# A change to a kernel

A Trainium2 kernel in raw Bass. Each change is traced through the code before it is run; then its result is given, and at the end why.

## The inputs

From the reference program:

~~~python
kernel_name = 'mk_cond_seq_d4_seqx_r4_2608f1'
~~~

The reference program's inputs, by name, type and shape:

~~~text
x: float32 [32, 64, 256]
cond_1024: float32 [32, 256]
mask_BxS_bf0: bool [32, 64]
L0_cond_w_adaln1: float32 [512, 256]
L0_cond_b_adaln1: float32 [512]
L0_cond_w_adaln2: float32 [512, 256]
L0_cond_b_adaln2: float32 [512]
L0_cond_wq: float32 [256, 256]
L0_cond_bq: float32 [256]
L0_cond_wk: float32 [256, 256]
L0_cond_bk: float32 [256]
L0_cond_wv: float32 [256, 256]
L0_cond_bv: float32 [256]
L0_cond_wo: float32 [256, 256]
L0_cond_bo: float32 [256]
L0_cond_w1: float32 [1024, 256]
L0_cond_b1: float32 [1024]
L0_cond_w2: float32 [256, 1024]
L0_cond_b2: float32 [256]
L1_cond_norm1_w: float32 [256]
L1_cond_norm1_b: float32 [256]
L1_cond_norm2_w: float32 [256]
L1_cond_norm2_b: float32 [256]
L1_cond_adaln1_W: float32 [256, 768]
L1_cond_adaln1_b: float32 [768]
L1_cond_adaln2_W: float32 [256, 768]
L1_cond_adaln2_b: float32 [768]
L1_cond_in_proj_W: float32 [256, 1024]
L1_cond_conv_w: float32 [512, 1, 4]
L1_cond_conv_b: float32 [512]
L1_cond_x_proj_W: float32 [512, 80]
L1_cond_dt_proj_W: float32 [16, 512]
L1_cond_dt_proj_b: float32 [512]
L1_cond_A_log: float32 [512, 32]
L1_cond_Dp: float32 [512]
L1_cond_out_proj_W: float32 [512, 256]
L1_cond_w1: float32 [256, 384]
L1_cond_w2: float32 [256, 384]
L1_cond_w3: float32 [384, 256]
L2_cond_Wqkv: float32 [256, 768]
L2_cond_Wproj: float32 [256, 256]
L2_cond_bproj: float32 [256]
L2_cond_W1: float32 [256, 1024]
L2_cond_b1: float32 [1024]
L2_cond_W2: float32 [1024, 256]
L2_cond_b2: float32 [256]
L2_cond_g1: float32 [256]
L2_cond_be1: float32 [256]
L2_cond_g2: float32 [256]
L2_cond_be2: float32 [256]
L2_cond_Wada: float32 [256, 1536]
L2_cond_bada: float32 [1536]
L3_cond_adaln_mamba_w: float32 [256, 768]
L3_cond_adaln_mamba_b: float32 [768]
L3_cond_adaln_mlp_w: float32 [256, 768]
L3_cond_adaln_mlp_b: float32 [768]
L3_cond_mlp_w1: float32 [256, 512]
L3_cond_mlp_w2: float32 [256, 512]
L3_cond_mlp_w3: float32 [512, 256]
L3_cond_fwd_in_w: float32 [256, 1024]
L3_cond_fwd_xproj_w: float32 [512, 640]
L3_cond_fwd_dt_bias: float32 [512]
L3_cond_fwd_A_log: float32 [512, 64]
L3_cond_fwd_D: float32 [512]
L3_cond_fwd_out_w: float32 [512, 256]
L3_cond_bwd_in_w: float32 [256, 1024]
L3_cond_bwd_xproj_w: float32 [512, 640]
L3_cond_bwd_dt_bias: float32 [512]
L3_cond_bwd_A_log: float32 [512, 64]
L3_cond_bwd_D: float32 [512]
L3_cond_bwd_out_w: float32 [512, 256]
~~~

## The kernel

This version passes the check below. Parts that the changes do not touch are left out, as marked.

~~~python
from contextlib import ExitStack
import numpy as np
import concourse.bass as bass
from concourse import mybir
P = 128
D = 256
KC = D // P
BATCH, SEQ = 32, 64
TOKENS = BATCH * SEQ
T = 512
NBLK = TOKENS // T
BB = T // SEQ
PAIRS = BB // 2
TT = T // P
HEADS, HD = 16, 16
HPC = P // HD
MLP = 1024
DI = 512
DC = DI // P
UN = 4
CREDIT = 16
# ... lines 22 to 39 left out
SITES = [
# ... lines 41 to 53 left out
SCALE, SHIFT, GATE = range(3)
ATTN = {
    0: dict(bq="L0_cond_bq", bk="L0_cond_bk", bv="L0_cond_bv", bo="L0_cond_bo",
            b1="L0_cond_b1", b2="L0_cond_b2", gated=False),
    2: dict(bq=None, bk=None, bv=None, bo="L2_cond_bproj", b1="L2_cond_b1", b2="L2_cond_b2", gated=True),
}
MAMBA = {
    1: dict(states=32, conv=True, hidden=3, dirs=("", ""), rank=16),
    3: dict(states=64, conv=False, hidden=4, dirs=("fwd_", "bwd_"), rank=None),
}
class Steps:
    def __init__(self, semaphore, names):
        self.semaphore, self.names, self.next = semaphore, names, 0
        self.place = {n: i + 1 for i, n in enumerate(names)}
        assert len(self.place) == len(names)
    def sem(self, name):
        assert self.names[self.next] == name, (self.names[self.next], name)
        self.next += 1
        return self.semaphore
    def count(self, block, name):
# ... lines 74 to 123 stand in the diff
        dve += [f"glu{j}"]
    pe += ["down0", "down1"]
    dve += ["end0", "end1"]
    return pe, act, dve, []
def build(nc, a, out):
    f32, bf16, u8 = mybir.dt.float32, mybir.dt.bfloat16, mybir.dt.uint8
    ALU, ACT, AX = mybir.AluOpType, mybir.ActivationFunctionType, mybir.AxisListType
    ds = bass.ds
    ctx = ExitStack()
    with ctx:
        def sb(name, shape, dt=f32):
            return ctx.enter_context(nc.sbuf_tensor(name, shape, dt))
        def sem(name):
            return ctx.enter_context(nc.semaphore(name))
        X = sb("x_stream", [P, KC, TOKENS])
        MOD = sb("modulation", [P, len(SITES), 3, KC, BATCH])
        VEC = sb("vectors", [P, NVEC])
        ZERO = sb("zero_col", [P, 1])
        EPSC = sb("eps_col", [P, 1])
        ONEC = sb("one_col", [P, 1])
# ... lines 144 to 146 left out
        MEAN = sb("mean_weights", [P, P])
        HMASK = sb("head_mask", [P, HPC])
        CAUSAL = sb("causal_add", [P, SEQ])
        KEYADD = sb("key_mask_add", [P, BATCH // 2, SEQ])
# ... lines 151 to 158 left out
        WC = sb("weights_c", [P, 15360])
        WORK = sb("work", [P, 21504])
        PS = ctx.enter_context(nc.psum_tensor("psum", [P, 8, T], f32))
        def region(base, at, *dims):
            n = int(np.prod(dims))
            v = base[:, at:at + n]
            if len(dims) == 1:
                return v
# ... lines 167 to 173 stand in the diff
        VBD = WORK[:, 7168:9216].rearrange("p (b h r d) -> p b h r d", b=BB, h=HEADS // 2, r=2)
        S = region(WORK, 9216, 2, HEADS, SEQ)
        PT = region(WORK, 11264, 2, HEADS // 2, P)
        AO = region(WORK, 13312, KC, T)
        G = region(WORK, 14336, MLP // P, T)
# ... lines 179 to 184 stand in the diff
        DT = region(WORK, 5120, DC, T)
        DTXT = region(WORK, 7168, TT, DI)
        UT = region(WORK, 9216, 2, TT, DI)
        DA = region(WORK, 13312, DC, T)
        HB = region(WORK, 15360, DC, T)
        PR = region(WORK, 17408, DC, T)
# ... lines 191 to 200 stand in the diff
        XPRE = region(WC, 6656, DC, T)
        YS = region(WC, 8704, DC, T)
        DTR = region(WC, 10752, T)
        mx = sb("row_max", [P, HEADS])
        sm = sb("row_sum", [P, HEADS])
        mx2 = sb("row_max2", [P, HEADS])
        WQKVO = region(WA, 0, KC, 4 * D)
# ... lines 208 to 214 stand in the diff
                   out=region(WC, o + 5120, DC, D)) for o in (0, 6144)]
        WM3 = dict(w1=region(WC, 12288, KC, 512), w2=region(WC, 13312, KC, 512), w3=region(WC, 14336, 4, D))
# ... lines 217 to 223 left out
        def vec(name, c):
            return ZERO[:, 0:1] if name is None else VEC[:, VCOL[name] + c:VCOL[name] + c + 1]
# ... lines 226 to 228 left out
        cond_silu_ready = sem("cond_silu_ready")
        mods_psum = sem("mods_psum")
# ... lines 231 to 236 stand in the diff
            steps.append({e: Steps(sem(f"{e}_steps{l}"), n)
                          for e, n in zip(("pe", "act", "dve", "pool"), lists)})
# ... lines 239 to 252 left out
        def _(sp):
            def load(dst, src, s):
                sp.dma_start(dst, src).then_inc(s, 16)
# ... lines 256 to 271 left out
                load(X[:, :, b * T:(b + 1) * T], a["x_t"].rearrange(kp, p=P)[:, :, b * T:(b + 1) * T], dma_x)
            for i, n in enumerate(("wq", "wk", "wv", "wo")):
# ... lines 274 to 287 stand in the diff
            sp.wait_ge(steps[0]["dve"].semaphore, steps[0]["dve"].before(NBLK))
# ... lines 289 to 312 left out
        def _(pe):
# ... lines 314 to 330 left out
            for l in range(4):
# ... lines 332 to 334 left out
                if l in MAMBA:
                    for n in ("input_ready", "c_psum", "sum_done"):
                        pe.sem_inc(scan_sems[l][n], CREDIT)
                pe.wait_ge(dma_w[l], 16 * NW[l])
                if l == 0:
# ... lines 340 to 371 stand in the diff
                                       [WQKVO[:, k, o:o + P] for k in range(KC)], hs, KC)
# ... lines 373 to 428 left out
                        for c in range(KC):
# ... lines 430 to 458 stand in the diff
                        if cfg["conv"]:
                            after("act", f"xs{d}")
# ... lines 461 to 500 stand in the diff
                            pe.wait_ge(ss["c_ready"], run + n - 1)
# ... lines 502 to 533 left out
                        with pe.Fori(0, N // UN - 1) as i:
# ... lines 535 to 552 stand in the diff
                               [m["w3"][:, k, c * P:(c + 1) * P] for k in range(cfg["hidden"])],
                               [GLU[:, k, :] for k in range(cfg["hidden"])], cfg["hidden"])
# ... lines 555 to 563 stand in the diff
            for l in range(4):
                st = steps[l]
                mine = st["act"]
                act.sem_inc(mine.semaphore, 1)
                if l in MAMBA:
# ... lines 569 to 588 stand in the diff
                                  bias=vec(cfg["b" + n], c)).then_inc(mine.sem(f"{n}{c}"), 1)
# ... lines 590 to 601 left out
                        for p in range(PAIRS):
# ... lines 603 to 607 left out
                            f(PT[:, p % 2, :, :], PS[:, 4:6, :].rearrange("p a (h n) -> p (a h) n", n=P),
                              ACT.Copy).then_inc(mine.sem(f"pt{p}"), 1)
                            after("pe", f"av{p}")
                            for c in range(KC):
# ... lines 612 to 618 stand in the diff
                              bias=vec(cfg["b1"], j)).then_inc(mine.sem(f"gelu{j}"), 1)
# ... lines 620 to 627 stand in the diff
                            for j in range(2 * DC):
                                after("pe", f"in{d}_{j}")
                                if j >= DC:
                                    f(Z[:, j - DC, :], PS[:, j - DC, :], ACT.Silu).then_inc(mine.sem(f"in{d}_{j}"), 1)
                                elif cfg["conv"]:
                                    f(XPRE[:, j, :], PS[:, 4 + j, :], ACT.Copy).then_inc(mine.sem(f"in{d}_{j}"), 1)
# ... lines 634 to 662 stand in the diff
                                n = i * UN + k
                                act.wait_ge(ss["input_ready"], runc + n * DC - DC)
                                for t in range(2):
                                    f(UT[:, k % 2, t, :], DTXT[:, t, :], ACT.Copy,
                                      scale=BT[:, t, ds(n, 1)]).then_inc(ss["scaled_act"], 1)
                                for j in range(DC):
                                    act.wait_ge(ss["state_ready"], runc + n * DC + (j + 1 - DC))
                                    seqs = DA[:, j, :].rearrange("p (b s) -> p b s", s=SEQ)
                                    dts = DT[:, j, :].rearrange("p (b s) -> p b s", s=SEQ)
                                    f(seqs[:, :, lo:lo + SEQ - 1], dts[:, :, lo:lo + SEQ - 1], ACT.Exp,
                                      scale=decay[:, j, ds(n, 1)]).then_inc(ss["decay_ready"], 1)
                                    if j == 0:
# ... lines 675 to 681 stand in the diff
        @block.vector
        def _(dve):
# ... lines 684 to 710 left out
            for i, s in enumerate(SITES):
                if s["norm"]:
# ... lines 713 to 720 left out
                    dve.drain()
            v.tensor_copy(ZERO[:, :], ZERO[:, :]).then_inc(mods_ready, 1)
# ... lines 723 to 759 stand in the diff
                                                   op0=ALU.add, op1=ALU.add).then_inc(mine.sem(name), 1)
                            return
                        v.scalar_tensor_tensor(out=seqs(tmp), in0=seqs(PS[:, bank, :]), scalar=bias,
                                               in1=mod(site, GATE, c), op0=ALU.add, op1=ALU.mult)
                        dve.drain()
                        v.tensor_tensor(xblk(c), xblk(c), tmp, ALU.add).then_inc(mine.sem(name), 1)
                        dve.drain()
# ... lines 767 to 773 stand in the diff
                                after("pe", f"tr{p - 2}")
                            add = KEYADD[:, ds(b * PAIRS + p, 1), :] if l == 0 else CAUSAL[:, :].unsqueeze(1)
# ... lines 776 to 800 left out
                            normalise(p)
# ... lines 802 to 808 stand in the diff
                        dve.drain()
# ... lines 810 to 816 stand in the diff
                        skip = "L1_cond_Dp" if l == 1 else f"L3_cond_{pre}D"
# ... lines 818 to 827 stand in the diff
                                    if shift == 0:
# ... lines 829 to 831 left out
                                    if d == 1:
# ... lines 833 to 841 stand in the diff
                            v.tensor_copy(C3[0:32, g, :], c[0:32, :])
                            v.tensor_copy(TMPB, c)
                            dve.drain()
                            v.tensor_tensor(R1, c, TMPB, ALU.subtract)
                            dve.drain()
                            v.tensor_copy(C3[32:64, g, :], R1[32:64, :])
# ... lines 848 to 868 stand in the diff
                            for t in range(2, TT):
# ... lines 870 to 885 left out
                            states(i * UN, False)
# ... lines 887 to 911 stand in the diff
                        v.tensor_tensor(GLU[:, j, :], SG[:, j, :], PS[:, 2 * j + 1, :],
                                        ALU.mult).then_inc(mine.sem(f"glu{j}"), 1)
# ... lines 914 to 918 left out
        def _(pool):
# ... lines 920 to 922 left out
            for r in range(2):
                g.affine_select(out=CAUSAL[64 * r:64 * r + 64, :], in_=CAUSAL[64 * r:64 * r + 64, :],
                                compare_op=ALU.is_ge, fill=-1e30, base=0, pattern=[[-1, SEQ]], channel_multiplier=1)
# ... lines 926 to 931 stand in the diff
                pool.sem_inc(mine.semaphore, 1)
# ... lines 933 to 999 left out
~~~

## The check

Each version is built for the chip and then run in the instruction-level simulator with its race detector on. The run must end, and the outputs must be finite and agree with the reference within bounds. A version can fail by a data race, a semaphore race, a deadlock, NaN or inf, wrong values, a read of memory that it has not written, or a refusal by the build. The simulator fills memory that was never written with NaN and refuses most reads of bytes that still belong to an earlier tile.

## Change 1, to the kernel above

~~~diff
--- before.py
+++ after.py
@@ -74,50 +74,48 @@
         return block * len(self.names) + (1 + self.place[name])
     def before(self, block):
         return block * len(self.names) + 1
+def norm_steps(name):
+    return [[f"{name}_mean", f"{name}_var"], [f"{name}_square", f"{name}_rstd"], [f"{name}_centred", f"{name}_h"]]
+PE_NORMS = ["ln2_mean", "next_mean", "ln2_var", "next_var"]
+ACT_NORMS = ["ln2_square", "next_square", "ln2_rstd", "next_rstd"]
+DVE_NORMS = ["ln2_centred", "next_centred", "ln2_h", "next_h"]
 def attention_steps():
-    pe, act, dve, pool = [], [], [], []
-    for name in ("ln1",):
-        pe += [f"{name}_mean", f"{name}_var"]
-        dve += [f"{name}_centred", f"{name}_h"]
-        act += [f"{name}_square", f"{name}_rstd"]
-    pe += ["q0", "q1", "k0", "k1", "v0", "v1", "score0", "score1"]
-    act += ["q0", "q1", "k0", "k1", "v0", "v1", "exp0"]
-    dve += ["sub0"]
+    pe = ["k0", "k1", "q0", "q1", "v0", "v1", "score0", "score1"]
+    act = ["k0", "k1", "q0", "q1", "v0", "v1", "exp0"]
+    dve, pool = ["sub0"], []
     for p in range(PAIRS):
         pool += [f"kbd{p}"]
         pe += [f"tr{p}", f"av{p}"] + ([f"score{p + 2}"] if p + 2 < PAIRS else [])
         act += ([f"exp{p + 1}"] if p + 1 < PAIRS else []) + [f"pt{p}", f"o{p}"]
         dve += ([f"sub{p + 1}"] if p + 1 < PAIRS else []) + [f"norm{p}"]
-    pe += ["proj0", "proj1", "ln2_mean", "ln2_var"]
-    dve += ["x0", "x1", "ln2_centred", "ln2_h"]
-    act += ["ln2_square", "ln2_rstd"]
+    pe += ["proj0", "proj1"] + PE_NORMS
+    dve += ["x0", "x1"] + DVE_NORMS
+    act += ACT_NORMS
     pe += [f"up{j}" for j in range(MLP // P)] + ["down0", "down1"]
     act += [f"gelu{j}" for j in range(MLP // P)]
     dve += ["end0", "end1"]
     return pe, act, dve, pool
 def mamba_steps(cfg):
-    pe, act, dve = ["ln1_mean", "ln1_var"], ["ln1_square", "ln1_rstd"], ["ln1_centred", "ln1_h"]
+    pe, act, dve = [], [], []
     for d in range(2):
         if d == 0 or not cfg["conv"]:
             pe += [f"in{d}_{j}" for j in range(2 * DC)]
             act += [f"in{d}_{j}" for j in range(2 * DC)]
         if cfg["conv"]:
-            dve += [f"conv{d}"]
+            dve += [f"conv{d}_{j}" for j in range(DC)]
             act += [f"xs{d}"]
             pe += [f"rank{d}"]
             act += [f"rank{d}"]
-        pe += [f"dt{d}_{j}" for j in range(DC)] + [f"B{d}", f"C{d}"]
-        act += [f"B{d}", f"soft{d}"]
-        dve += [f"C{d}", f"dt{d}"]
-        pe += [f"dtx{d}_{t}" for t in range(TT)]
-        act += [f"dtx{d}_{t}" for t in range(TT)]
-        dve += [f"y{d}"]
+        pe += [f"dt{d}_{j}" for j in range(DC)] + [f"C{d}", f"B{d}", f"dtx{d}"]
+        act += [f"soft{d}_0", f"soft{d}_1", f"B{d}", f"dtx{d}"]
+        dve += [f"relu{d}", f"C{d}", f"dtx{d}_0", f"dtx{d}_1"]
+        dve += [f"y{d}_{j}" for j in range(DC)]
         if d == 1 or not cfg["conv"]:
             pe += [f"out{d}_{j}" for j in range(KC)]
             dve += [f"x{d}_{j}" for j in range(KC)]
-    pe += ["ln2_mean", "ln2_var"]
-    act += ["ln2_square", "ln2_rstd"]
-    dve += ["ln2_centred", "ln2_h"]
+    pe += PE_NORMS
+    act += ACT_NORMS
+    dve += DVE_NORMS
     for j in range(cfg["hidden"]):
         pe += [f"gate{j}", f"up{j}"]
         act += [f"silu{j}"]
@@ -167,7 +165,8 @@
             names = "abcd"[:len(dims)]
             return v.rearrange(f"p ({' '.join(names)}) -> p {' '.join(names)}",
                                **{k: s for k, s in zip(names[1:], dims[1:])})
-        H = region(WORK, 0, KC, T)
+        H = H1 = sb("normed1", [P, KC, T])
+        H2 = region(WORK, 0, KC, T)
         Q = region(WORK, 1024, KC, T)
         KF = region(WORK, 2048, KC, T)
         KBD = region(WORK, 3072, 2, KC, 2, HPC * SEQ)
@@ -179,6 +178,8 @@
         XC_A = region(WORK, 18432, KC, T)
         SQ_A = region(WORK, 19456, KC, T)
         RSTD_A = region(WORK, 20480, T)
+        LN_A = (XC_A, SQ_A, RSTD_A)
+        NEXT_A = (region(WORK, 3072, KC, T), region(WORK, 4096, KC, T), region(WORK, 5120, T))
         TMP_A = region(WORK, 20992, T)
         Z = region(WORK, 1024, DC, T)
         XS = region(WORK, 3072, DC, T)
@@ -191,10 +192,12 @@
         CB = region(WORK, 19456, 2, T)
         BT = region(WORK, 20480, TT, 64)
         C3 = WORK[0:96, 20736:21248].bitcast(bf16).rearrange("p (g t) -> p g t", g=2)
-        R1 = PR[0:96, 0, :]
-        TMPB = PR[0:96, 1, 0:256].bitcast(bf16)
+        R1 = DA[0:96, 0, :]
+        TMPB = DA[0:96, 1, 0:256].bitcast(bf16)
         XC_M, SQ_M = region(WORK, 9216, KC, T), region(WORK, 10240, KC, T)
         RSTD_M, TMP_M = region(WORK, 11264, T), region(WORK, 11776, T)
+        LN_M = (XC_M, SQ_M, RSTD_M)
+        NEXT_M = (region(WORK, 7168, KC, T), region(WORK, 8192, KC, T), region(WORK, 12288, T))
         SOFT = PR
         SG = region(WORK, 13312, 4, T)
         GLU = region(WORK, 15360, 4, T)
@@ -208,7 +211,7 @@
         W1A, W2A = region(WA, 2048, KC, MLP), region(WA, 4096, MLP // P, D)
         W1 = dict(inp=region(WC, 0, KC, 2 * DI), rank=region(WC, 2048, DC, 16), B=region(WC, 2112, DC, 32),
                   C=WC[:, 2240:2624].rearrange("p (k g c) -> p k g c", k=DC, g=1),
-                  dt=WC[0:16, 2624:3136], out=region(WC, 3136, DC, D))
+                  dt=region(WC, 2624, 1, 512), out=region(WC, 3136, DC, D))
         WM1 = dict(w1=region(WC, 4160, KC, 384), w2=region(WC, 4928, KC, 384), w3=region(WC, 5696, 3, D))
         W3 = [dict(inp=region(WC, o, KC, 2 * DI), dt=region(WC, o + 2048, DC, DI), B=region(WC, o + 4096, DC, 64),
                    C=WC[:, o + 4352:o + 5120].rearrange("p (k g c) -> p k g c", k=DC, g=2),
@@ -231,6 +234,9 @@
         mods_ready = sem("mods_ready")
         decay_exp = sem("decay_exp")
         vbd_zeroed = sem("vbd_zeroed")
+        rank_zeroed = sem("rank_zeroed")
+        lead = [{e: Steps(sem(f"{e}_lead{l}"), n) for e, n in zip(("pe", "act", "dve"), norm_steps("lead"))}
+                for l in range(4)]
         steps = []
         for l in range(4):
             lists = attention_steps() if l in ATTN else mamba_steps(MAMBA[l])
@@ -274,14 +280,14 @@
                 load(WQKVO[:, :, i * D:(i + 1) * D], a[f"L0_cond_{n}"].rearrange(kp, p=P), dma_w[0])
             load(W1A, a["L0_cond_w1"].rearrange(kp, p=P), dma_w[0])
             load(W2A, a["L0_cond_w2"].rearrange(kp, p=P), dma_w[0])
-            sp.wait_ge(mods_psum, 1)
+            sp.wait_ge(rank_zeroed, 1)
             xp = a["L1_cond_x_proj_W"].rearrange(kp, p=P)
             load(W1["inp"], a["L1_cond_in_proj_W"].rearrange(kp, p=P), dma_w[1])
             load(W1["rank"], xp[:, :, 0:16], dma_w[1])
             load(W1["B"], xp[:, :, 16:48], dma_w[1])
             for c in range(3):
                 load(W1["C"][:, :, 0, 32 * c:32 * c + 32], xp[:, :, 48:80], dma_w[1])
-            load(W1["dt"], a["L1_cond_dt_proj_W"], dma_w[1])
+            load(W1["dt"][0:16, 0, :], a["L1_cond_dt_proj_W"], dma_w[1])
             load(W1["out"], a["L1_cond_out_proj_W"].rearrange(kp, p=P), dma_w[1])
             for n in ("w1", "w2", "w3"):
                 load(WM1[n], a[f"L1_cond_{n}"].rearrange(kp, p=P), dma_w[1])
@@ -340,32 +346,38 @@
                     pe.wait_ge(mods_ready, 1)
                 else:
                     pe.wait_ge(steps[l - 1]["dve"].semaphore, steps[l - 1]["dve"].before(NBLK))
+                def average(bank, moving, done):
+                    for k in range(KC):
+                        last = nc.tensor.matmul(PS[:, bank, :], MEAN[:, :], moving[k],
+                                                start=(k == 0), stop=(k == KC - 1))
+                    last.then_inc(done, 1)
+                LN, NEXT = (LN_A, NEXT_A) if l in ATTN else (LN_M, NEXT_M)
+                ld = lead[l]
+                average(0, [X[:, k, 0:T] for k in range(KC)], ld["pe"].sem("lead_mean"))
+                pe.wait_ge(ld["act"].semaphore, ld["act"].count(0, "lead_square") - 1)
+                average(1, [LN[1][:, k, :] for k in range(KC)], ld["pe"].sem("lead_var"))
                 with pe.Fori(0, NBLK) as b:
                     def after(engine, name):
                         pe.wait_ge(st[engine].semaphore, st[engine].count(b, name))
                     pe.wait_ge(st["dve"].semaphore, st["dve"].before(b))
-                    def norm(n, bank_mean, bank_var, sq, ready):
-                        if ready is not None:
-                            after("dve", ready)
-                        for k in range(KC):
-                            last = nc.tensor.matmul(PS[:, bank_mean, :], MEAN[:, :], X[:, k, ds(b * T, T)],
-                                                    start=(k == 0), stop=(k == KC - 1))
-                        last.then_inc(mine.sem(f"{n}_mean"), 1)
-                        after("act", f"{n}_square")
-                        for k in range(KC):
-                            last = nc.tensor.matmul(PS[:, bank_var, :], MEAN[:, :], sq[:, k, :],
-                                                    start=(k == 0), stop=(k == KC - 1))
-                        last.then_inc(mine.sem(f"{n}_var"), 1)
+                    def norms(bank, ready):
+                        after("dve", ready)
+                        average(bank, [X[:, k, ds(b * T, T)] for k in range(KC)], mine.sem("ln2_mean"))
+                        nxt = ((b + 1) % NBLK) * T
+                        average(6, [X[:, k, ds(nxt, T)] for k in range(KC)], mine.sem("next_mean"))
+                        after("act", "ln2_square")
+                        average(bank + 1, [LN[1][:, k, :] for k in range(KC)], mine.sem("ln2_var"))
+                        after("act", "next_square")
+                        average(7, [NEXT[1][:, k, :] for k in range(KC)], mine.sem("next_var"))
                     def linear(name, psum, weights, moving, chunks):
                         for k in range(chunks):
                             last = nc.tensor.matmul(psum, weights[k], moving[k],
                                                     start=(k == 0), stop=(k == chunks - 1))
                         last.then_inc(mine.sem(name), 1)
                     if l in ATTN:
-                        norm("ln1", 0, 1, SQ_A, None)
-                        after("dve", "ln1_h")
-                        hs = [H[:, k, :] for k in range(KC)]
-                        for i, n in enumerate("qk"):
+                        hs = [H1[:, k, :] for k in range(KC)]
+                        h2 = [H2[:, k, :] for k in range(KC)]
+                        for i, n in ((1, "k"), (0, "q")):
                             for c in range(KC):
                                 o = i * D + c * P
                                 linear(f"{n}{c}", PS[:, 2 + 2 * i + c, :],
@@ -430,29 +442,34 @@
                             o = 3 * D + c * P
                             linear(f"proj{c}", PS[:, c, :], [WQKVO[:, k, o:o + P] for k in range(KC)],
                                    [AO[:, k, :] for k in range(KC)], KC)
-                        norm("ln2", 2, 3, SQ_A, "x1")
+                        norms(2, "x1")
                         after("dve", "ln2_h")
                         for j in range(MLP // P):
+                            if j == 2:
+                                after("act", "next_rstd")
                             linear(f"up{j}", PS[:, (4 + j) % 8, :],
-                                   [W1A[:, k, j * P:(j + 1) * P] for k in range(KC)], hs, KC)
+                                   [W1A[:, k, j * P:(j + 1) * P] for k in range(KC)], h2, KC)
+                        last = [None] * KC
+                        for k in range(MLP // P):
+                            after("act", f"gelu{k}")
+                            for c in range(KC):
+                                last[c] = nc.tensor.matmul(PS[:, 4 + c, :], W2A[:, k, c * P:(c + 1) * P], G[:, k, :],
+                                                           start=(k == 0), stop=(k == MLP // P - 1))
+                                if k == 0 and c == 0:
+                                    after("act", "gelu1")
                         for c in range(KC):
-                            after("act", f"gelu{MLP // P - 1}")
-                            linear(f"down{c}", PS[:, 4 + c, :],
-                                   [W2A[:, k, c * P:(c + 1) * P] for k in range(MLP // P)],
-                                   [G[:, k, :] for k in range(MLP // P)], MLP // P)
+                            last[c].then_inc(mine.sem(f"down{c}"), 1)
                         continue
                     cfg, ss = MAMBA[l], scan_sems[l]
                     N = cfg["states"]
-                    norm("ln1", 0, 1, SQ_M, None)
-                    after("dve", "ln1_h")
-                    hs = [H[:, k, :] for k in range(KC)]
+                    hs = [H1[:, k, :] for k in range(KC)]
+                    h2 = [H2[:, k, :] for k in range(KC)]
                     for d in range(2):
                         w = W1 if l == 1 else W3[d]
                         if d == 0 or not cfg["conv"]:
-                            if d == 1:
-                                after("dve", "y0")
-                                after("dve", "x0_1")
                             for j in range(2 * DC):
+                                if d == 1 and j in (2, 3):
+                                    after("dve", f"x0_{j - 2}")
                                 linear(f"in{d}_{j}", PS[:, (4 + j) % 8, :],
                                        [w["inp"][:, k, j * P:(j + 1) * P] for k in range(KC)], hs, KC)
                         xs = [XS[:, k, :] for k in range(DC)]
@@ -461,40 +478,40 @@
                             if d == 0:
                                 after("act", f"in{d}_{2 * DC - 1}")
                             else:
-                                after("dve", "y0")
+                                after("dve", f"y0_{DC - 1}")
                             linear(f"rank{d}", PS[0:16, 3, :], [w["rank"][:, k, :] for k in range(DC)], xs, DC)
                             after("act", f"rank{d}")
                             for j in range(DC):
-                                nc.tensor.matmul(PS[:, 4 + j, :], w["dt"][:, j * P:(j + 1) * P], DTR[0:16, :],
+                                nc.tensor.matmul(PS[:, 4 + j, :], w["dt"][:, 0, j * P:(j + 1) * P], DTR,
                                                  start=True, stop=True).then_inc(mine.sem(f"dt{d}_{j}"), 1)
                         else:
-                            after("act", f"in{d}_{2 * DC - 1}")
+                            after("act", f"in{d}_{DC - 1}")
                             for j in range(DC):
                                 linear(f"dt{d}_{j}", PS[:, 4 + j, :],
                                        [w["dt"][:, k, j * P:(j + 1) * P] for k in range(DC)], xs, DC)
+                            after("act", f"in{d}_{2 * DC - 1}")
+                        for g in range(N // 32):
+                            for k in range(DC):
+                                last = nc.tensor.matmul(PS[0:96, 1 + g, :], w["C"][:, k, g, :], XS[:, k, :],
+                                                        start=(k == 0), stop=(k == DC - 1))
+                        last.then_inc(mine.sem(f"C{d}"), 1)
                         for t in range(TT):
                             for k in range(DC):
                                 last = nc.tensor.matmul(PS[:, 0, t * N:(t + 1) * N],
                                                         XS[:, k, t * P:(t + 1) * P], w["B"][:, k, :],
                                                         start=(k == 0), stop=(k == DC - 1))
                         last.then_inc(mine.sem(f"B{d}"), 1)
-                        for g in range(N // 32):
-                            for k in range(DC):
-                                last = nc.tensor.matmul(PS[0:96, 1 + g, :], w["C"][:, k, g, :], XS[:, k, :],
-                                                        start=(k == 0), stop=(k == DC - 1))
-                        last.then_inc(mine.sem(f"C{d}"), 1)
-                        after("dve", f"dt{d}")
-                        for t in range(TT):
-                            for j in range(DC):
+                        for j in range(DC):
+                            if j % 2 == 0:
+                                after("dve", f"dtx{d}_{j // 2}")
+                            for t in range(TT):
                                 last = nc.tensor.transpose(PS[:, 4 + t, j * P:(j + 1) * P],
                                                            HB[:, j, t * P:(t + 1) * P], IDENT[:, :])
-                            last.then_inc(mine.sem(f"dtx{d}_{t}"), 1)
+                        last.then_inc(mine.sem(f"dtx{d}"), 1)
                         run = (b * 2 + d) * N + CREDIT
                         runc = (b * 2 + d) * (N * DC) + CREDIT
                         run2 = (b * 2 + d) * (N * 2) + CREDIT
-                        after("act", f"dtx{d}_{TT - 1}")
-                        after("act", f"B{d}")
-                        after("dve", f"C{d}")
+                        after("act", f"dtx{d}")
                         for j in range(DC):
                             nc.tensor.matmul(PS[:, j, :], IDB[:, :], ZROW[:, :], start=True, stop=False)
                         def spread_c(n):
@@ -535,18 +552,24 @@
                             states(i * UN, False)
                         states(N - UN, True)
                         if d == 1 or not cfg["conv"]:
-                            after("dve", f"y{d}")
+                            pe.wait_ge(ss["c_ready"], run + N)
+                            last = [None] * KC
+                            for k in range(DC):
+                                after("dve", f"y{d}_{k}")
+                                for c in range(KC):
+                                    last[c] = nc.tensor.matmul(PS[:, 6 + c, :], w["out"][:, k, c * P:(c + 1) * P],
+                                                               HB[:, k, :], start=(k == 0), stop=(k == DC - 1))
                             for c in range(KC):
-                                linear(f"out{d}_{c}", PS[:, 4 + c, :],
-                                       [w["out"][:, k, c * P:(c + 1) * P] for k in range(DC)],
-                                       [HB[:, k, :] for k in range(DC)], DC)
+                                last[c].then_inc(mine.sem(f"out{d}_{c}"), 1)
                     m = WM1 if l == 1 else WM3
-                    norm("ln2", 0, 1, SQ_M, "x1_1")
+                    norms(0, "x1_1")
                     after("dve", "ln2_h")
                     for j in range(cfg["hidden"]):
+                        if j == 3:
+                            after("act", "next_rstd")
                         for n, key, o in (("gate", "w1", 0), ("up", "w2", 1)):
                             linear(f"{n}{j}", PS[:, 2 * j + o, :],
-                                   [m[key][:, k, j * P:(j + 1) * P] for k in range(KC)], hs, KC)
+                                   [m[key][:, k, j * P:(j + 1) * P] for k in range(KC)], h2, KC)
                     after("dve", f"glu{cfg['hidden'] - 1}")
                     for c in range(KC):
                         linear(f"down{c}", PS[:, c, :],
@@ -555,9 +578,14 @@
         @block.scalar
         def _(act):
             f = nc.scalar.activation
+            EXP_LN, GELU, SILU = 6, 10, 18
+            def tables(which):
+                act.add_instruction(mybir.InstLoadActFuncSet(
+                    name=nc.get_next_instruction_name(), engine=act.engine, act_func_set_id=which, ins=[], outs=[]))
             act.wait_ge(dma_small, 16 * NSMALL)
             act.wait_ge(const_ready, 3)
             f(CSILU[:, :, :], COND[:, :, :], ACT.Silu).then_inc(cond_silu_ready, 1)
+            tables(EXP_LN)
             f(A1[:, :, :], A1[:, :, :], ACT.Exp)
             f(A3[:, :, :, :], A3[:, :, :, :], ACT.Exp).then_inc(decay_exp, 1)
             act.wait_ge(mods_ready, 1)
@@ -569,20 +597,37 @@
                     ss = scan_sems[l]
                     for n in ("scaled_act", "decay_ready", "c_ready"):
                         act.sem_inc(ss[n], CREDIT)
+                def square(xc, sq, done):
+                    f(sq, xc, ACT.Square).then_inc(done, 1)
+                def rsqrt(bank, rstd, done):
+                    f(rstd, PS[:, bank, :], ACT.Ln, bias=EPSC[:, 0:1])
+                    act.drain()
+                    f(rstd, rstd, ACT.Exp, scale=-0.5).then_inc(done, 1)
+                LN, NEXT = (LN_A, NEXT_A) if l in ATTN else (LN_M, NEXT_M)
+                ld = lead[l]
+                tables(EXP_LN)
+                act.wait_ge(ld["dve"].semaphore, ld["dve"].count(0, "lead_centred") - 1)
+                square(LN[0], LN[1], ld["act"].sem("lead_square"))
+                act.wait_ge(ld["pe"].semaphore, ld["pe"].count(0, "lead_var") - 1)
+                rsqrt(1, LN[2], ld["act"].sem("lead_rstd"))
+                if l in MAMBA:
+                    tables(SILU)
                 with act.Fori(0, NBLK) as b:
                     def after(engine, name):
                         act.wait_ge(st[engine].semaphore, st[engine].count(b, name))
-                    def norm(n, bank_var, xc, sq, rstd):
-                        after("dve", f"{n}_centred")
-                        f(sq, xc, ACT.Square).then_inc(mine.sem(f"{n}_square"), 1)
-                        after("pe", f"{n}_var")
-                        f(rstd, PS[:, bank_var, :], ACT.Ln, bias=EPSC[:, 0:1])
-                        act.drain()
-                        f(rstd, rstd, ACT.Exp, scale=-0.5).then_inc(mine.sem(f"{n}_rstd"), 1)
+                    def norms(bank):
+                        after("dve", "ln2_centred")
+                        square(LN[0], LN[1], mine.sem("ln2_square"))
+                        after("dve", "next_centred")
+                        square(NEXT[0], NEXT[1], mine.sem("next_square"))
+                        after("pe", "ln2_var")
+                        rsqrt(bank + 1, LN[2], mine.sem("ln2_rstd"))
+                        after("pe", "next_var")
+                        rsqrt(7, NEXT[2], mine.sem("next_rstd"))
                     if l in ATTN:
                         cfg = ATTN[l]
-                        norm("ln1", 1, XC_A, SQ_A, RSTD_A)
-                        for i, (n, dst) in enumerate((("q", Q), ("k", KF))):
+                        tables(EXP_LN)
+                        for i, n, dst in ((1, "k", KF), (0, "q", Q)):
                             for c in range(KC):
                                 after("pe", f"{n}{c}")
                                 f(dst[:, c, :], PS[:, 2 + 2 * i + c, :], ACT.Identity,
@@ -612,7 +657,8 @@
                                 last = f(AO[:, c, p * P:(p + 1) * P], PS[:, 6 + p % 2, c * P:(c + 1) * P],
                                          ACT.Identity, bias=vec(cfg["bv"], c))
                             last.then_inc(mine.sem(f"o{p}"), 1)
-                        norm("ln2", 3, XC_A, SQ_A, RSTD_A)
+                        norms(2)
+                        tables(GELU)
                         for j in range(MLP // P):
                             after("pe", f"up{j}")
                             f(G[:, j, :], PS[:, (4 + j) % 8, :], ACT.Gelu,
@@ -620,8 +666,9 @@
                         continue
                     cfg, ss = MAMBA[l], scan_sems[l]
                     N = cfg["states"]
-                    norm("ln1", 1, XC_M, SQ_M, RSTD_M)
                     for d in range(2):
+                        if d == 1:
+                            tables(SILU)
                         decay = A1 if l == 1 else A3[:, d, :, :]
                         dt_bias = "L1_cond_dt_proj_b" if l == 1 else f"L3_cond_{cfg['dirs'][d]}dt_bias"
                         if d == 0 or not cfg["conv"]:
@@ -634,29 +681,33 @@
                                 else:
                                     f(XS[:, j, :], PS[:, 4 + j, :], ACT.Silu).then_inc(mine.sem(f"in{d}_{j}"), 1)
                         if cfg["conv"]:
-                            after("dve", f"conv{d}")
                             for j in range(DC):
+                                after("dve", f"conv{d}_{j}")
                                 last = f(XS[:, j, :], HB[:, j, :], ACT.Silu, bias=vec("L1_cond_conv_b", j))
                             last.then_inc(mine.sem(f"xs{d}"), 1)
                             after("pe", f"rank{d}")
                             f(DTR[0:16, :], PS[0:16, 3, :], ACT.Copy).then_inc(mine.sem(f"rank{d}"), 1)
-                        after("pe", f"B{d}")
-                        f(BT[:, :, 0:N], PS[:, 0, 0:TT * N].rearrange("p (t n) -> p t n", t=TT),
-                          ACT.Copy).then_inc(mine.sem(f"B{d}"), 1)
-                        after("dve", f"C{d}")
+                        tables(EXP_LN)
+                        after("dve", f"relu{d}")
                         for j in range(DC):
                             f(SOFT[:, j, :], PS[:, 4 + j, :], ACT.Abs, bias=vec(dt_bias, j))
                         act.drain()
                         f(SOFT, SOFT, ACT.Exp, scale=-1.0)
                         act.drain()
-                        f(SOFT, SOFT, ACT.Ln, bias=ONEC[:, 0:1]).then_inc(mine.sem(f"soft{d}"), 1)
-                        for t in range(TT):
-                            after("pe", f"dtx{d}_{t}")
-                            f(DTXT[:, t, :], PS[:, 4 + t, :], ACT.Copy).then_inc(mine.sem(f"dtx{d}_{t}"), 1)
+                        for h in range(2):
+                            f(SOFT[:, 2 * h:2 * h + 2, :], SOFT[:, 2 * h:2 * h + 2, :], ACT.Ln,
+                              bias=ONEC[:, 0:1]).then_inc(mine.sem(f"soft{d}_{h}"), 1)
+                        after("pe", f"B{d}")
+                        f(BT[:, :, 0:N], PS[:, 0, 0:TT * N].rearrange("p (t n) -> p t n", t=TT),
+                          ACT.Copy).then_inc(mine.sem(f"B{d}"), 1)
+                        after("pe", f"dtx{d}")
+                        for t in range(2):
+                            last = f(DTXT[:, t, :], PS[:, 4 + t, :], ACT.Copy)
+                        last.then_inc(mine.sem(f"dtx{d}"), 1)
                         run = (b * 2 + d) * N + CREDIT
                         runc = (b * 2 + d) * (N * DC) + CREDIT
                         act.drain()
-                        after("dve", f"dt{d}")
+                        after("dve", f"dtx{d}_1")
                         lo = 1 - d
                         with act.Fori(0, N // UN) as i:
                             for k in range(UN):
@@ -675,7 +726,8 @@
                                         act.wait_ge(ss["c_psum"], run + n + 1)
                                         act.wait_ge(ss["prod_ready"], runc + n * DC - DC)
                                         f(CB[:, k % 2, :], PS[:, 6 + k % 2, :], ACT.Copy).then_inc(ss["c_ready"], 1)
-                    norm("ln2", 1, XC_M, SQ_M, RSTD_M)
+                    norms(0)
+                    tables(SILU)
                     for j in range(cfg["hidden"]):
                         after("pe", f"gate{j}")
                         f(SG[:, j, :], PS[:, 2 * j, :], ACT.Silu).then_inc(mine.sem(f"silu{j}"), 1)
@@ -723,37 +775,56 @@
             for l in range(4):
                 st = steps[l]
                 mine = st["dve"]
-                dve.drain()
-                dve.sem_inc(mine.semaphore, 1)
                 if l in MAMBA:
                     for n in ("scaled_dve", "state_ready"):
                         dve.sem_inc(scan_sems[l][n], CREDIT)
                 if l == 0:
                     dve.wait_ge(dma_x, 16 * NBLK)
+                def seqs(ap):
+                    return ap.rearrange("p (b s) -> p b s", s=SEQ)
+                def modulation(site, kind, c, b):
+                    return MOD[:, site, kind, c, ds(b * BB, BB)].unsqueeze(2).broadcast_to([P, BB, SEQ])
+                def centre(bank, xc, b, done):
+                    for c in range(KC):
+                        last = v.tensor_tensor(xc[:, c, :], X[:, c, ds(b * T, T)], PS[:, bank, :], ALU.subtract)
+                    last.then_inc(done, 1)
+                def modulate(site, xc, rstd, h, b, done):
+                    for c in range(KC):
+                        v.tensor_tensor(xc[:, c, :], xc[:, c, :], rstd, ALU.mult)
+                    dve.drain()
+                    for c in range(KC):
+                        v.tensor_tensor(seqs(xc[:, c, :]), seqs(xc[:, c, :]), modulation(site, SCALE, c, b), ALU.mult)
+                    dve.drain()
+                    for c in range(KC):
+                        last = v.tensor_tensor(seqs(h[:, c, :]), seqs(xc[:, c, :]), modulation(site, SHIFT, c, b),
+                                               ALU.add)
+                    last.then_inc(done, 1)
+                LN, NEXT = (LN_A, NEXT_A) if l in ATTN else (LN_M, NEXT_M)
+                ld = lead[l]
+                dve.drain()
+                dve.wait_ge(ld["pe"].semaphore, ld["pe"].count(0, "lead_mean") - 1)
+                centre(0, LN[0], 0, ld["dve"].sem("lead_centred"))
+                dve.wait_ge(ld["act"].semaphore, ld["act"].count(0, "lead_rstd") - 1)
+                modulate(2 * l, LN[0], LN[2], H1, 0, ld["dve"].sem("lead_h"))
+                dve.drain()
+                dve.sem_inc(mine.semaphore, 1)
                 with dve.Fori(0, NBLK) as b:
                     def after(engine, name):
                         dve.wait_ge(st[engine].semaphore, st[engine].count(b, name))
                     def xblk(c):
                         return X[:, c, ds(b * T, T)]
                     def mod(site, kind, c):
-                        return MOD[:, site, kind, c, ds(b * BB, BB)].unsqueeze(2).broadcast_to([P, BB, SEQ])
-                    def seqs(ap):
-                        return ap.rearrange("p (b s) -> p b s", s=SEQ)
-                    def norm(n, site, bank_mean, xc, rstd):
-                        after("pe", f"{n}_mean")
-                        for c in range(KC):
-                            last = v.tensor_tensor(xc[:, c, :], xblk(c), PS[:, bank_mean, :], ALU.subtract)
-                        last.then_inc(mine.sem(f"{n}_centred"), 1)
-                        after("act", f"{n}_rstd")
-                        for c in range(KC):
-                            v.tensor_tensor(xc[:, c, :], xc[:, c, :], rstd, ALU.mult)
-                        dve.drain()
-                        for c in range(KC):
-                            v.tensor_tensor(seqs(xc[:, c, :]), seqs(xc[:, c, :]), mod(site, SCALE, c), ALU.mult)
-                        dve.drain()
-                        for c in range(KC):
-                            last = v.tensor_tensor(seqs(H[:, c, :]), seqs(xc[:, c, :]), mod(site, SHIFT, c), ALU.add)
-                        last.then_inc(mine.sem(f"{n}_h"), 1)
+                        return modulation(site, kind, c, b)
+                    def norms(bank):
+                        nxt = (b + 1) % NBLK
+                        after("pe", "ln2_mean")
+                        centre(bank, LN[0], b, mine.sem("ln2_centred"))
+                        after("pe", "next_mean")
+                        centre(6, NEXT[0], nxt, mine.sem("next_centred"))
+                        after("act", "ln2_rstd")
+                        modulate(2 * l + 1, LN[0], LN[2], H2, b, mine.sem("ln2_h"))
+                        after("act", "next_rstd")
+                        modulate(2 * l, NEXT[0], NEXT[2], H1, nxt, mine.sem("next_h"))
                     def residual(name, c, bank, bias, site, tmp):
                         if site is None:
                             v.scalar_tensor_tensor(out=xblk(c), in0=PS[:, bank, :], scalar=bias, in1=xblk(c),
@@ -767,7 +838,6 @@
                     if l in ATTN:
                         cfg = ATTN[l]
                         site = lambda i: 2 * l + i if cfg["gated"] else None
-                        norm("ln1", 2 * l, 0, XC_A, RSTD_A)
                         def sub(p):
                             after("pe", f"score{p}")
                             if p >= 2:
@@ -802,7 +872,7 @@
                         for c in range(KC):
                             after("pe", f"proj{c}")
                             residual(f"x{c}", c, c, vec(cfg["bo"], c), site(0), TMP_A)
-                        norm("ln2", 2 * l + 1, 2, XC_A, RSTD_A)
+                        norms(2)
                         for c in range(KC):
                             after("pe", f"down{c}")
                             residual(f"end{c}", c, 4 + c, vec(cfg["b2"], c), site(1), TMP_A)
@@ -810,7 +880,6 @@
                         continue
                     cfg, ss = MAMBA[l], scan_sems[l]
                     N = cfg["states"]
-                    norm("ln1", 2 * l, 0, XC_M, RSTD_M)
                     for d in range(2):
                         pre = cfg["dirs"][d]
                         dt_bias = "L1_cond_dt_proj_b" if l == 1 else f"L3_cond_{pre}dt_bias"
@@ -818,10 +887,11 @@
                         if cfg["conv"]:
                             if d == 1:
                                 dve.drain()
-                            after("act", f"in0_{DC - 1}")
                             for tap in range(3, -1, -1):
                                 shift = 3 - tap
                                 for j in range(DC):
+                                    if shift == 0:
+                                        after("act", f"in0_{j}")
                                     col = VCONV + j * 4 + tap
                                     wt = VEC[:, col:col + 1]
                                     src, dst = seqs(XPRE[:, j, :]), seqs(HB[:, j, :])
@@ -833,9 +903,15 @@
                                         to, fr = fr, to
                                     last = v.scalar_tensor_tensor(out=dst[:, :, to], in0=src[:, :, fr], scalar=wt,
                                                                   in1=dst[:, :, to], op0=ALU.mult, op1=ALU.add)
+                                    if shift == 3:
+                                        last.then_inc(mine.sem(f"conv{d}_{j}"), 1)
                                 if shift < 3:
                                     dve.drain()
-                            last.then_inc(mine.sem(f"conv{d}"), 1)
+                        for j in range(DC):
+                            after("pe", f"dt{d}_{j}")
+                            last = v.tensor_scalar(DT[:, j, :], PS[:, 4 + j, :], vec(dt_bias, j), 0.0,
+                                                   ALU.add, ALU.max)
+                        last.then_inc(mine.sem(f"relu{d}"), 1)
                         after("pe", f"C{d}")
                         for g in range(N // 32):
                             c = PS[0:96, 1 + g, :]
@@ -848,21 +924,24 @@
                             v.tensor_copy(TMPB[64:96, :], R1[64:96, :])
                             dve.drain()
                             last = v.tensor_tensor(C3[64:96, g, :], R1[64:96, :], TMPB[64:96, :], ALU.subtract)
+                            if g == N // 32 - 1:
+                                last.then_inc(mine.sem(f"C{d}"), 1)
                             dve.drain()
-                        for j in range(DC):
-                            last = v.tensor_scalar(DT[:, j, :], PS[:, 4 + j, :], vec(dt_bias, j), 0.0,
-                                                   ALU.add, ALU.max)
-                        last.then_inc(mine.sem(f"C{d}"), 1)
+                        first = 0 if d == 0 else SEQ - 1
+                        v.memset(DA.rearrange("p j (b s) -> p (j b) s", s=SEQ)[:, :, first:first + 1], 0.0)
+                        for h in range(2):
+                            two = slice(2 * h, 2 * h + 2)
+                            after("act", f"soft{d}_{h}")
+                            v.tensor_tensor(DT[:, two, :], DT[:, two, :], SOFT[:, two, :], ALU.add)
+                            dve.drain()
+                            v.tensor_tensor(HB[:, two, :], DT[:, two, :], XS[:, two, :],
+                                            ALU.mult).then_inc(mine.sem(f"dtx{d}_{h}"), 1)
                         dve.drain()
-                        after("act", f"soft{d}")
-                        v.tensor_tensor(DT, DT, SOFT, ALU.add)
+                        after("pe", f"dtx{d}")
+                        for t in range(2, TT):
+                            v.tensor_copy(DTXT[:, t, :], PS[:, 4 + t, :])
                         dve.drain()
-                        v.tensor_tensor(HB, DT, XS, ALU.mult)
-                        first = 0 if d == 0 else SEQ - 1
-                        v.memset(DA.rearrange("p j (b s) -> p (j b) s", s=SEQ)[:, :, first:first + 1], 0.0)\
-                            .then_inc(mine.sem(f"dt{d}"), 1)
-                        dve.drain()
-                        after("act", f"dtx{d}_{TT - 1}")
+                        after("act", f"B{d}")
                         runc = (b * 2 + d) * (N * DC) + CREDIT
                         def scale_input(n, parity):
                             dve.wait_ge(ss["input_ready"], runc + n * DC - DC)
@@ -887,25 +966,26 @@
                         states(N - UN, True)
                         dve.drain()
                         dve.wait_ge(ss["sum_done"], runc + N * DC)
+                        into = YS if l == 1 and d == 0 else HB
+                        for j in range(DC):
+                            last = v.scalar_tensor_tensor(out=into[:, j, :], in0=XS[:, j, :], scalar=vec(skip, j),
+                                                          in1=PS[:, j, :], op0=ALU.mult, op1=ALU.add)
+                            if l == 1 and d == 0:
+                                last.then_inc(mine.sem(f"y{d}_{j}"), 1)
+                        dve.drain()
                         if l == 1 and d == 0:
+                            continue
+                        if l == 1:
                             for j in range(DC):
-                                last = v.scalar_tensor_tensor(out=YS[:, j, :], in0=XS[:, j, :], scalar=vec(skip, j),
-                                                              in1=PS[:, j, :], op0=ALU.mult, op1=ALU.add)
-                            last.then_inc(mine.sem(f"y{d}"), 1)
+                                v.tensor_tensor(HB[:, j, :], HB[:, j, :], YS[:, j, :], ALU.add)
                             dve.drain()
-                            continue
                         for j in range(DC):
-                            v.scalar_tensor_tensor(out=HB[:, j, :], in0=XS[:, j, :], scalar=vec(skip, j),
-                                                   in1=PS[:, j, :], op0=ALU.mult, op1=ALU.add)
-                        dve.drain()
-                        if l == 1:
-                            v.tensor_tensor(HB, HB, YS, ALU.add)
-                            dve.drain()
-                        v.tensor_tensor(HB, HB, Z, ALU.mult).then_inc(mine.sem(f"y{d}"), 1)
+                            v.tensor_tensor(HB[:, j, :], HB[:, j, :], Z[:, j, :],
+                                            ALU.mult).then_inc(mine.sem(f"y{d}_{j}"), 1)
                         for c in range(KC):
                             after("pe", f"out{d}_{c}")
-                            residual(f"x{d}_{c}", c, 4 + c, ZERO[:, 0:1], 2 * l, TMP_M)
-                    norm("ln2", 2 * l + 1, 0, XC_M, RSTD_M)
+                            residual(f"x{d}_{c}", c, 6 + c, ZERO[:, 0:1], 2 * l, TMP_M)
+                    norms(0)
                     for j in range(cfg["hidden"]):
                         after("pe", f"up{j}")
                         after("act", f"silu{j}")
@@ -926,6 +1006,11 @@
             pool.drain()
             g.memset(VBD, 0.0).then_inc(vbd_zeroed, 1)
             pool.sem_inc(const_ready, 1)
+            pool.wait_ge(mods_psum, 1)
+            g.memset(W1["dt"], 0.0)
+            g.memset(DTR, 0.0)
+            pool.drain()
+            pool.sem_inc(rank_zeroed, 1)
             for l in range(4):
                 st = steps[l]
                 mine = st["pool"]
~~~

### Trace

1. The hunks in order.
 - Step lists: `norm_steps` and the `PE_NORMS` triple are new, k precedes q, `conv`, `soft` and `y` are split, and `dt{d}` becomes `relu{d}`.
 - Buffers: `H1` is a new SBUF tensor and `H2` is WORK 0..1024. `NEXT_A` (3072..5632) and `NEXT_M` (7168..9216, 12288..12800) appear. R1 and TMPB move from PR to DA.
 - `W1["dt"]` becomes 128 partitions. New semaphores are `rank_zeroed` and four `lead` triples. SP now waits on `rank_zeroed`.
 - PE: a lead norm, a paired norm on banks 6/7, new down and out nests, C before B, transposes by j, fewer waits before the scan.
 - ACT: explicit table loads, lead, paired norm, soft in halves, DTXT for t=0,1.
 - DVE: lead, paired norm, early relu, DTXT for t=2,3, y per chunk. Pool: memsets of `W1["dt"]` and DTR.

2. Do the names match issue order? `Steps.sem` asserts it. PE attention issues `((1, "k"), (0, "q"))`, as listed. Norms issue ln2_mean, next_mean, ln2_var, next_var on PE; squares then rstds on ACT; ln2_centred, next_centred, ln2_h, next_h on DVE. Mamba PE: dt, C, B, dtx. ACT: soft0, soft1, B, dtx. DVE: relu, C, dtx_0, dtx_1, y. All agree. `last[c].then_inc` attaches to the k=last matmuls in c order, and matmuls complete in program order.

3. Lead counts: `count(0, name) - 1` is the place, 1 or 2, and the lead semaphores start at 0 with no initial increment. PE lead_mean → DVE centred (1) → ACT square (1) → PE var (2) → ACT rstd (2) → DVE h. There is no cycle. DVE increments `mine.semaphore` only after lead_h and a drain, so PE's `before(0)` = 1 covers H1. At l=0 the `before(0)` wait that used to stand ahead of the first mean was for an increment issued ahead of `dve.wait_ge(dma_x, ...)`, so it never ordered X for PE; PE's own wait on X would lie in lines 314 to 334, which are left out. At l>0 PE first waits for the last `end1`.

4. The wrapped block: b=0 gives nxt=1, b=2 gives 3, b=3 gives 0. Block b's residuals write another X range than nxt. The b=3 H1 is discarded, since the next lead rewrites it. H1 is overwritten by next_h after PE's q/k/v or in1 reads, because next_mean follows proj or out.

5. NEXT_A lies over KBD (3072..7168). Next-block kbd needs KF, produced after PE's `before(b+1)`, which follows next_h. The pool lines are left out; HMASK suggests a whole rewrite of KBD. NEXT_M lies over DTXT and UT, whose last scan reads precede x1_1. Neither pair overlaps LN, SG (13312) or GLU (15360).

6. PSUM in attention norms: banks 2, 3, 6, 7. up2 goes to bank 6 and waits `next_rstd`; next_centred's read of bank 6 comes before next_square, next_var, next_rstd. Down writes bank 4 after gelu0 and bank 5 after gelu1. In Mamba, gate3/up3 use 6/7 and wait `next_rstd`; with three hidden chunks 6/7 go untouched until the next block.

7. Q after K: does the score still wait for Q? Lines 373 to 428 are left out. Printed order puts ACT's v0, v1 after q1, so a wait for v1 covers Q; a wait for kbd alone would not. Scores need V's or Q's banks if they sit in 0..3, which makes a covering wait likely, though it is not visible.

8. Rank padding: Pool memsets WC 2624..3136 and DTR after `mods_psum`, drains, then increments. SP loads 16 rows of dt afterwards, and PE's `dma_w[1]` wait carries both. K=128 then reads zeros in rows 16..127. Pool's wait stands after its `const_ready` increment, so nothing loops.

9. Tables: EXP_LN is active for norms, Exp, Abs and Ln; SILU for in, xs and gates; GELU for gelu. Lead ends with SILU for Mamba, each block ends with SILU, and d=1 reloads it. Every function falls under a set whose name fits; the Trainium skill page "ScalarE: Activation LUTs" says cheap functions are in every set. Which sets the ids 6, 10 and 18 stand for is not given.

10. Mamba front. `relu` reads 4..7 and writes DT; ACT's Abs waits `relu{d}`, so the two engines do not meet in a bank. ACT writes SOFT=PR while DVE splits C in DA: hence the move of R1. DA's column memset follows the C drain; ACT's decay writes wait `dtx{d}_1`, later in DVE's queue with drains between. For d=1, ACT's scan writes to DA ended before the y0 steps. `soft_0` comes after all Abs reads, so transposes into 4..7 are safe.

11. Waits removed before the scan: `B{d}` and `C{d}`. PE now has only `after("act", f"dtx{d}")`. ACT issues B before dtx, so bank 0 has been read. PE itself waited for `dtx{d}_1`, later than C in DVE's count, so C3 and banks 1, 2 are done. Both are closed.

12. DVE's new copies: `v.tensor_copy(DTXT[:, t, :], PS[:, 4 + t, :])` for t=2,3 read banks 6 and 7. Does PE write bank 6 before that ends? `spread_c` opens with `pe.wait_ge(ss["c_ready"], run + n - 1)`; at n=0 this is run-1, already met, and ACT's dtx says nothing of DVE's copies. If spread_c(0) runs before any wait for `scaled_dve`, this is a race. If the first state waits for scaled inputs first, DVE's copies, drain and `scale_input` come earlier and it closes. Lines 502 to 533, which decide it, are left out.

13. Scan end: PE waits `c_ready` run+N before out writes 6/7, covering ACT's last CB reads. HB chunk k is read after y_k. For l=3, d=1: in1_0 and in1_1 use 4/5, free after y0_3; in1_2 and in1_3 use 6/7 and wait x0_0, x0_1. XS and Z were read by DVE before y0_3. For l=1, rank1 waits y0_3 and ACT's xs1, after the last CB read.

14. DTXT ownership: ACT scales t=0,1 that it copied itself and drained; DVE scales t=2,3 likewise, waiting for ACT's B for BT. No cross-engine wait is missing there.

15. Weighing: the printed lines show no certain fault. The riskiest access is DVE's read of banks 6/7 beside the first spread_c; the closing wait would be PE's on `scaled_dve`, whose place is unprinted. Next is Q's wait. The matching guard for out on 6/7 (`run + N`) shows bank reuse handled elsewhere. The forecast leans to a pass, with a data race on bank 6 as the main alternative.

Verdict before the run: it passes the check (chance of passing: 59 in 100).

### Result

The version failed with a data race.

~~~text
PsumBankConflict: PSUM bank conflict (core 0): PE WRITE(psum) and the earlier DVE READ(psum) both use PSUM bank 6, partitions 0-31, and nothing orders them: the earlier instruction is DVE instruction #277 and engine PE is only synchronized with DVE instructions through #276.
Prior Instruction I-5667 : DVE TensorCopy wait:S[pe_steps1]>=R[DVE_tmp_5664] out=[dt.float32@work_set+8192:[[21504, 128], [1, 512]]] in=[dt.float32@psum_set+3072:[[4096, 128], [1, 512]]] 
Current Instruction I-695 :  PE Matmult wait:S[c_ready1]>=R[PE_tmp_692] out=[dt.float32@psum_set+3072:[[4096, 128], [1, 512]]] in=[dt.bfloat16@work_set+41472:[[43008, 96], [1, 512]], dt.bfloat16@row_selector_set:[[32, 96], [0, 128]]] start_tensor_calc=True stop_tensor_calc=True tile_size=(128, 128) tile_position=(0, 0)  update:S[c_psum1]++1
~~~

## Trying a fix

Step 12 found it. DVE #277 is the `t=2` `tensor_copy`, `psum_set+3072` to `work_set+8192`; PE's I-695, updating `c_psum1`, is the `spread_c` matmul rewriting bank 6. PE needs completion of both copies, so a new DVE step, `evac{d}`, follows `t=3` and covers bank 7 too.

~~~diff
--- before.py
+++ after.py
@@ -109,5 +109,5 @@
         pe += [f"dt{d}_{j}" for j in range(DC)] + [f"C{d}", f"B{d}", f"dtx{d}"]
         act += [f"soft{d}_0", f"soft{d}_1", f"B{d}", f"dtx{d}"]
-        dve += [f"relu{d}", f"C{d}", f"dtx{d}_0", f"dtx{d}_1"]
+        dve += [f"relu{d}", f"C{d}", f"dtx{d}_0", f"dtx{d}_1", f"evac{d}"]
         dve += [f"y{d}_{j}" for j in range(DC)]
         if d == 1 or not cfg["conv"]:
@@ -513,4 +513,5 @@
                         run2 = (b * 2 + d) * (N * 2) + CREDIT
                         after("act", f"dtx{d}")
+                        after("dve", f"evac{d}")
                         for j in range(DC):
                             nc.tensor.matmul(PS[:, j, :], IDB[:, :], ZROW[:, :], start=True, stop=False)
@@ -940,5 +941,6 @@
                         after("pe", f"dtx{d}")
                         for t in range(2, TT):
-                            v.tensor_copy(DTXT[:, t, :], PS[:, 4 + t, :])
+                            last = v.tensor_copy(DTXT[:, t, :], PS[:, 4 + t, :])
+                        last.then_inc(mine.sem(f"evac{d}"), 1)
                         dve.drain()
                         after("act", f"B{d}")
~~~

PE now passes `evac{d}` before any scan matmul, so both copies have left banks 6 and 7. They wait only for PE's earlier `dtx{d}`, so no cycle appears. The name sits after `dtx{d}_1` in list and issue order, and every count comes from the list, so blocks stay aligned. A drain separates its increment from `dtx{d}_1`. The remaining risk is a later fault that this race hid, in unprinted scan lines or in layers 2 and 3. Chance of passing: 77 in 100.

The patched version passed the check.

The run confirms the added order: with `evac{d}` awaited, the bank 6 conflict is gone and no later fault showed; the patched version was not run on a chip. It is a cure, covering bank 7 as well. DVE keeps its half of the copies. Given up is the overlap of those copies with PE's zero-fill of banks 0 to 3, since the wait stands before it. The wait could also stand just after the zero-fill, ahead of the first `spread_c`, and would then keep that overlap.

## Why change 1 failed

Two engines that touch one PSUM bank and quadrant must be ordered; the message applies this, and the Trainium skill page "PSUM — Partial Sum Buffer" states it. Before the change ACT copied all four banks and PE waited for its last `dtx{d}_{TT - 1}`. The change gave banks 6 and 7 to DVE and left PE waiting for ACT's copies alone. The left-out scan lines cannot be read here, but the message shows that no wait in them ordered the `t=2` copy before this matmul.

On a chip an actual overlap raises `PSUM_COLLISION`, and colliding reads mostly return wrong data; not run there.

The trace in hindsight. Step 12 found the pair and the already met `run-1`, but left it open on a possible `scaled_dve` wait, and step 15 then forecast a pass. The printed lines favoured the fault: DVE's copies carried no increment, and "ACT's dtx says nothing of DVE's copies". Step 15 took the guard `run + N` before out as evidence that reuse was handled; that wait concerns ACT's CB reads at the scan's end, not DVE's reads at its start.

Step 14 checked who owns `DTXT` in SBUF, but not the banks it came from.

Step 1 misread one name: DVE's old `dt{d}` gave way to `dtx{d}_0` and `dtx{d}_1`, while `relu{d}` is new and marks work that the old `C{d}` covered. This has no part in the failure.

Step 7's doubt about Q's wait was not reported; the patched version leaves it unchanged and its run raised nothing. Step 3's order, step 8's padding and step 11's account of `B{d}` and `C{d}` stand.

To carry over. When part of a PSUM evacuation moves to another engine, check that the next writer of those banks is also ordered after that engine's reads, by its own wait or through another engine's, and test any credit-based wait at its first trip, where it may already be met.
